# A change to a kernel

A Trainium2 kernel in raw Bass. Each change is traced through the code before it is run; then its result is given, and at the end why.

## The inputs

From the reference program:

~~~python
kernel_name = 'mk_lm_tower_d4_tok_ids512_r4_46eee4'
~~~

The reference program's inputs, by name, type and shape:

~~~text
x: int32 [2, 1024]
L0_tok_feature_table: float32 [121, 37]
L0_tok_special_embed: float32 [4, 128]
L0_tok_W1: float32 [37, 64]
L0_tok_b1: float32 [64]
L0_tok_W2: float32 [64, 128]
L0_tok_b2: float32 [128]
L0_attn_Wq: float32 [128, 128]
L0_attn_bq: float32 [128]
L0_attn_Wk: float32 [128, 128]
L0_attn_bk: float32 [128]
L0_attn_Wv: float32 [128, 128]
L0_attn_bv: float32 [128]
L0_ffn_fc1_w: float32 [512, 128]
L0_ffn_fc1_b: float32 [512]
L0_ffn_fc2_w: float32 [64, 512]
L0_ffn_fc2_b: float32 [64]
L1_attn_w_attn: float32 [128, 1544]
L1_attn_w_proj: float32 [512, 128]
L1_ffn_ln_g: float32 [128]
L1_ffn_ln_b: float32 [128]
L1_ffn_w_r: float32 [8, 128]
L1_ffn_b_r: float32 [8]
L1_ffn_W1: float32 [8, 128, 512]
L1_ffn_b1: float32 [8, 512]
L1_ffn_W2: float32 [8, 512, 128]
L1_ffn_b2: float32 [8, 128]
L2_attn_w_qkv: float32 [384, 128]
L2_attn_w_proj: float32 [128, 128]
L2_attn_b_proj: float32 [128]
L2_ffn_pos_w: float32 [128, 1, 3]
L2_ffn_pos_b: float32 [128]
L2_ffn_qkv_w: float32 [384, 128]
L2_ffn_qkv_b: float32 [384]
L2_ffn_wo_w: float32 [128, 128]
L2_ffn_wo_b: float32 [128]
L3_attn_Lambda_re: float32 [64]
L3_attn_Lambda_im: float32 [64]
L3_attn_B: float32 [64, 128, 2]
L3_attn_C: float32 [128, 64, 2]
L3_attn_D: float32 [128]
L3_attn_log_step: float32 [64]
L3_ffn_gate_w: float32 [128, 16]
L3_ffn_gate_b: float32 [16]
L3_ffn_shared_w1: float32 [128, 192]
L3_ffn_shared_b1: float32 [192]
L3_ffn_shared_w2: float32 [96, 128]
L3_ffn_shared_b2: float32 [128]
L3_ffn_shared_act: float32 [5]
L3_ffn_expert_w1: float32 [16, 128, 192]
L3_ffn_expert_b1: float32 [16, 192]
L3_ffn_expert_w2: float32 [16, 96, 128]
L3_ffn_expert_b2: float32 [16, 128]
L3_ffn_expert_act: float32 [16, 5]
~~~

## The kernel

This version passes the check below. Parts that the changes do not touch are left out, as marked.

~~~python
from contextlib import ExitStack
import numpy as np
import concourse.bass as bass
from concourse import mybir
F32 = mybir.dt.float32
I32 = mybir.dt.int32
ACT = mybir.ActivationFunctionType
ALU = mybir.AluOpType
AX = mybir.AxisListType
P = 128
D = 128
B = 2
S = 1024
N = B * S
TILES = N // P
CH = S // P
BF16 = mybir.dt.bfloat16
VOC = 121
# ... lines 19 to 23 left out
    def sem(name):
        m.signals.append(nc.alloc_semaphore(prefix + name))
        return m.signals[-1]
# ... lines 27 to 68 left out
SCORE_UNITS = 10
SCORES = [("near", 0, 0), ("near", 1, 0), ("mid", 1, 0), ("near", 2, 0), ("far", 2, 0), ("far", 2, 1),
# ... lines 71 to 77 left out
        sem = signals(nc, m, f"{name}_")
# ... lines 79 to 130 left out
def load_stage(nc, m, w):
    with ExitStack() as ctx:
        def raw(name, shape, dt=F32):
            return ctx.enter_context(nc.sbuf_tensor(f"raw_{name}", shape, dt))
        sem = signals(nc, m, "")
# ... lines 136 to 178 left out
        def _(act):
            for i, (_, dst) in enumerate(jobs):
                act.wait_ge(turned, i + 1)
                r, c = dst.shape
                act.activation(dst, ps[0:r, i % 8, 0:c], ACT.Copy).then_inc(copied, 1)
# ... lines 184 to 193 left out
def stage_l0_tables(nc, m, w):
    with ExitStack() as ctx:
        def sb(name, shape, dt=F32):
            return ctx.enter_context(nc.sbuf_tensor(f"l0_{name}", shape, dt))
        sem = signals(nc, m, "l0_")
# ... lines 199 to 206 left out
        rden = sb("rden", [VOC, B])
# ... lines 208 to 218 left out
        SC = float(D) ** -0.5
# ... lines 220 to 250 left out
        def _(act):
            act.wait_ge(pe_step, 1)
            act.activation(featT[:, :], ps_a[0:37, 0:VOC], ACT.Copy).then_inc(act_step, 1)
            act.wait_ge(pe_step, 2)
            act.activation(m.w1f[:, :], ps_f[:, :], ACT.Copy).then_inc(act_step, 1)
# ... lines 256 to 260 left out
            act.activation(emb_nT[:, :], ps_e[:, 0:VOC], ACT.Copy).then_inc(act_step, 1)
# ... lines 262 to 266 left out
            for b in range(B):
                act.activation(prob[:, b, :], ps_s[0:VOC, b * VOC:(b + 1) * VOC], ACT.Exp, bias=nmx[:, b:b + 1],
                               scale=SC).then_inc(act_step, 1)
            act.wait_ge(pe_step, 12)
            act.activation(probT[:, :, :].rearrange("p b v -> p (b v)"), ps_f[0:VOC, 0:B * VOC], ACT.Copy).then_inc(act_step, 1)
# ... lines 272 to 338 left out
def stage_l0_ffn(nc, m, w):
    NP = N // 2
    with ExitStack() as ctx:
        def sb(name, shape, dt=F32):
            return ctx.enter_context(nc.sbuf_tensor(f"l0f_{name}", shape, dt))
        sem = signals(nc, m, "l0f_")
# ... lines 345 to 351 left out
        ps_o = ctx.enter_context(nc.psum_tensor("l0f_ps_o", [P, 2, BANK], F32))
        pairs_summed, pairs_copied = sem("pairs_summed"), sem("pairs_copied")
        hid_ready, hid_done, out_ready, out_done, dup = (sem(x) for x in ("hid_ready", "hid_done", "out_ready", "out_done", "dup"))
# ... lines 355 to 357 left out
        def _(pe):
# ... lines 359 to 379 left out
            for t in range(TILES):
# ... lines 381 to 387 left out
                if t % 4 == 3:
                    ins.then_inc(out_ready, 1)
        @block.scalar
        def _(act):
            for b in range(B):
                act.wait_ge(pairs_summed, b + 1)
                act.activation(sT[:, b * BANK:(b + 1) * BANK], ps_s[:, b, :], ACT.Copy).then_inc(pairs_copied, 1)
# ... lines 395 to 400 left out
        def _(dve):
# ... lines 402 to 404 left out
            dve.tensor_scalar(fc2_bd[:, :].rearrange("p (d two) -> p d two", two=2),
                              m.fc2_b[:, :].unsqueeze(2).broadcast_to([1, 64, 2]), 0.5, None, ALU.mult).then_inc(dup, 1)
# ... lines 407 to 409 left out
            for g in range(TILES // 4):
                dve.wait_ge(out_ready, g + 1)
                dve.tensor_copy(m.h[:, 4 * g:4 * g + 4, :], ps_o[:, g % 2, :].rearrange("p (t d) -> p t d", t=4)).then_inc(out_done, 1)
# ... lines 413 to 417 left out
        def sb(name, shape, dt=F32):
            return ctx.enter_context(nc.sbuf_tensor(f"l1_{name}", shape, dt))
# ... lines 420 to 428 left out
def l1_gates(nc, m, r):
    with ExitStack() as ctx:
        def sb(name, shape, dt=F32):
            return ctx.enter_context(nc.sbuf_tensor(f"l1g_{name}", shape, dt))
        sem = signals(nc, m, "l1g_")
# ... lines 434 to 469 left out
        def _(pool):
# ... lines 471 to 477 left out
            pool.tensor_copy(r.pick[:, :, :], rows[:, :].unsqueeze(2).broadcast_to([P, RET_H, P])).then_inc(picked, 1)
            pool.tensor_copy(r.pickquad[:, :, :].rearrange("p q (h x) -> p (q h) x", x=32),
                             rows[:, :].unsqueeze(2).broadcast_to([P, RET_H, 32])).then_inc(picked, 1)
        @block.scalar
        def _(act):
            act.wait_ge(dve_step, 2)
            act.activation(u[:, :], w1[:, :], ACT.Exp, scale=-1.0).then_inc(act_step, 1)
# ... lines 485 to 532 left out
def l1_heads(nc, m, r):
    FAR, MID, NEAR = 0, 1, 2
    RING = 3
    with ExitStack() as ctx:
        def sb(name, shape, dt=F32):
            return ctx.enter_context(nc.sbuf_tensor(f"l1h_{name}", shape, dt))
        sem = signals(nc, m, "l1h_")
# ... lines 540 to 546 left out
        rden = sb("rden", [P, 2 * P])
# ... lines 548 to 611 left out
        def _(pe):
# ... lines 613 to 668 left out
            def values(n, u):
# ... lines 670 to 676 left out
                last = u == SCORE_UNITS - 1 or SCORES[u + 1][1] != c
# ... lines 678 to 696 left out
        def _(dve):
# ... lines 698 to 742 left out
            def norm(n, c):
# ... lines 744 to 747 left out
                dve.tensor_scalar(rden[:, :], yps[:, 1, 0:2 * P], 1e-6, None, ALU.max).then_inc(den_step, 1)
                dve.wait_ge(den_step, 2 * (4 * n + c) + 1)
                dve.reciprocal(rden[:, :], rden[:, :]).then_inc(den_step, 1)
                dve.wait_ge(den_step, 2 * (4 * n + c) + 2)
                dve.tensor_tensor(yT[:, c % 2, :, :], yps[:, 0, :].rearrange("p (z t) -> p z t", z=2),
                                  rden[:, :].unsqueeze(1).broadcast_to([P, 2, 2 * P]), ALU.mult).then_inc(normed, 1)
            def out(n, c, bank):
# ... lines 755 to 757 left out
                hh = m.h[:, (n // 2) * CH + 2 * c:(n // 2) * CH + 2 * c + 2, :]
                dve.tensor_tensor(hh, hh, bank[:, 0:256].rearrange("p (e d) -> p e d", e=2), ALU.add).then_inc(added, 1)
# ... lines 760 to 771 left out
        def _(act):
            aux_at = [0]
            def scores(n, u):
# ... lines 775 to 779 left out
                act.activation(score[:, job % RING, :, 0:width], work[:, :, 0:width], ACT.Square, scale=float(RET_D) ** -0.5).then_inc(squared, 1)
            def fade_(n, k, bank):
# ... lines 782 to 788 left out
                def past(level, a, width, ref):
                    return act.activation(fade[:, level, t0 + a:t0 + a + width], bank[:, a:a + width], ACT.Exp, bias=down[:, ref:ref + 1],
                                          scale=0.5)
                if k == 2:
                    act.activation(fade[:, FAR, 0:BANK], bank, ACT.Exp, bias=up[:, 3:4], scale=-0.5).then_inc(fade_ready, 1)
# ... lines 794 to 850 left out
        def sb(x, shape, dt=F32):
            return ctx.enter_context(nc.sbuf_tensor(f"{name}_{x}", shape, dt))
        sem = signals(nc, m, f"{name}_")
# ... lines 854 to 905 left out
def l1_experts(nc, m, r):
# ... lines 907 to 909 left out
    with ExitStack() as ctx:
        def sb(name, shape, dt=F32):
            return ctx.enter_context(nc.sbuf_tensor(f"l1e_{name}", shape, dt))
        sem = signals(nc, m, "l1e_")
# ... lines 914 to 940 left out
        def _(sp):
            def load(n):
# ... lines 943 to 945 left out
                sp.dma_start(w1[:, n % STAGES, :], r.W1_dram[bass.ds(e, 1), :, :].rearrange("e p f -> p (e f)")).then_inc(w1_in[n % STAGES], 16)
            def rows(n):
                if n % NB == 0:
                    sp.wait_ge(scattered[n // NB], 16 * 2 * CH)
# ... lines 950 to 962 left out
        def _(pool):
            def scatter(b, t, k):
                pool.indirect_dma_start(rows_dram[b], bass.IndirectOffsetOnAxis(r.slot[:, k, b * CH + t:b * CH + t + 1], axis=0),
                                        r.hn[:, b * CH + t, :], None).then_inc(scattered[b], 16)
            def gather(b, t, k):
                pool.indirect_dma_start(back[:, b, t, k, :], None, outs_dram[b],
                                        bass.IndirectOffsetOnAxis(r.slot[:, k, b * CH + t:b * CH + t + 1], axis=0)).then_inc(gathered[b][t // 2], 16)
            def stage(n):
# ... lines 971 to 974 left out
                pool.tensor_copy(w2[:, n % STAGES, :].unsqueeze(1), w2_all[:, bass.ds(e, 1), :]).then_inc(w2_staged, 1)
# ... lines 976 to 1045 left out
        def _(act):
            def flip(n):
# ... lines 1048 to 1050 left out
                act.activation(xT[:, n % 2, :], ps_x[:, n % 2, 0:P], ACT.Identity, bias=r.ln_b[:, 0:1], scale=r.ln_g[:, 0:1]).then_inc(xT_ready, 1)
# ... lines 1052 to 1061 left out
            for g in range(4):
                act.wait_ge(gates_turned, g + 1)
                act.activation(gT[:, g * BANK:(g + 1) * BANK], banks[g], ACT.Copy).then_inc(gates_in, 1)
# ... lines 1065 to 1075 left out
        def _(dve):
            def bias(n):
# ... lines 1078 to 1081 left out
                dve.tensor_tensor(pre[:, n % 2, :, :], ps_u[:, n % 2, :].rearrange("p (c s) -> p c s", c=4),
                                  b1[:, n % STAGES, :].unsqueeze(2).broadcast_to([P, 4, P]), ALU.add).then_inc(pre_ready, 1)
# ... lines 1084 to 1088 left out
            def combine(b, t):
                hh = m.h[:, b * CH + t, :]
                for k in range(2):
                    dve.scalar_tensor_tensor(hh, back[:, b, t, k, :], r.share[:, k, b * CH + t:b * CH + t + 1], hh,
                                             ALU.mult, ALU.add).then_inc(h_step, 1)
                    dve.wait_ge(h_step, 2 * (b * CH + t) + k + 1)
            dve.tensor_tensor(m.h[:, :, :], m.h[:, :, :], m.xn[:, :, :], ALU.add).then_inc(xn_added, 1)
            dve.wait_ge(xn_added, 1)
            for g in range(4):
                dve.wait_ge(bias_ready, g + 1)
                hh = m.h[:, 4 * g:4 * g + 4, :]
                dve.tensor_tensor(hh, hh, ps_b[:, g % 2, :].rearrange("p (t d) -> p t d", t=4), ALU.add).then_inc(bias_added, 1)
# ... lines 1101 to 1115 left out
def stage_l1_ffn(nc, m, w):
    with ExitStack() as ctx:
        def sb(name, shape, dt=F32):
            return ctx.enter_context(nc.sbuf_tensor(f"l1f_{name}", shape, dt))
# ... lines 1120 to 1132 left out
        with nc.Block() as block:
# ... lines 1134 to 1137 left out
            def _(sp):
# ... lines 1139 to 1142 left out
                for b in range(B):
                    sp.dma_start(r.rows_dram[b].rearrange("(n p) d -> p n d", p=P),
                                 zero[:, :].unsqueeze(1).broadcast_to([P, L1_BLOCKS, D])).then_inc(r.s_cleared, 16)
# ... lines 1146 to 1155 left out
def stage_l2_attn(nc, m, w):
    H, HW, ROLL = 8, 16, 32
    GROUPS = TILES // 4
    with ExitStack() as ctx:
        def sb(name, shape, dt=F32):
            return ctx.enter_context(nc.sbuf_tensor(f"l2_{name}", shape, dt))
        sem = signals(nc, m, "l2_")
# ... lines 1163 to 1174 left out
        oT = sb("oT", [P, S])
# ... lines 1176 to 1179 left out
        ps_t = ctx.enter_context(nc.psum_tensor("l2_ps_t", [P, BANK], F32))
# ... lines 1181 to 1183 left out
        o_ready, o_turned, oT_in, spread, y_in, regrouped, yT_in, out_ready, out_used = (
            sem(x) for x in ("o_ready", "o_turned", "oT_in", "spread", "y_in", "regrouped", "yT_in", "out_ready", "out_used"))
# ... lines 1186 to 1191 left out
        def _(pe):
# ... lines 1193 to 1204 left out
            for g in range(GROUPS):
                b = g // 2
                pe.wait_ge(o_ready, g + 1)
                if g >= 1:
                    pe.wait_ge(oT_in, g)
                for t in range(4):
                    ins = pe.transpose(ps_t[:, t * P:(t + 1) * P], o[:, g % 2, t, :], m.ident)
                ins.then_inc(o_turned, 1)
# ... lines 1213 to 1216 left out
                pe.wait_ge(oT_in, g + 1)
                if b >= 1:
                    pe.wait_ge(out_used, 2 * b)
# ... lines 1220 to 1227 left out
                for half in range(2):
# ... lines 1229 to 1232 left out
                    ins.then_inc(out_ready, 1)
        @block.scalar
        def _(act):
            def fetch_qkv(g):
                act.wait_ge(qkv_ready, g + 1)
                act.activation(qkv[:, g % 3, :, :], ps_q[:, :, 0:3 * D], ACT.Copy).then_inc(qkv_in, 1)
# ... lines 1239 to 1242 left out
            for g in range(GROUPS):
                b = g // 2
                act.wait_ge(normed, g + 1)
                act.activation(e[:, :, :, :], s[:, :, :, :], ACT.Exp, scale=float(HW) ** -0.5).then_inc(exps, 1)
                act.wait_ge(o_turned, g + 1)
                if g % 2 == 0:
# ... lines 1249 to 1251 left out
                    act.activation(oT[:, 0:BANK - ROLL], ps_t[:, ROLL:BANK], ACT.Copy).then_inc(oT_in, 1)
                else:
                    act.activation(oT[:, BANK - ROLL:S - ROLL], ps_t[:, :], ACT.Copy).then_inc(oT_in, 1)
# ... lines 1255 to 1265 left out
                for half in range(2):
                    act.activation(to[:, 0:15, 4 * half:4 * half + 4, :], of[:, half, 0:15, :, :], ACT.Copy)
                    place = (to[:, 15, 0:4, :] if half == 0 else yT[:, 0:ROLL].rearrange("p (h r) -> p h r", r=8))
# ... lines 1269 to 1271 left out
        def _(pool):
            def products(g):
                pool.wait_ge(qkv_in, g + 1)
                for t in range(4):
                    if g >= 1:
                        pool.wait_ge(qk_used, 4 * (g - 1) + t + 1)
                    q = qkv[:, g % 3, t, 0:D].rearrange("p (h d) -> p h d", h=H).unsqueeze(2).broadcast_to([P, H, H, HW])
                    k = qkv[:, g % 3, t, D:2 * D].rearrange("p (h d) -> p h d", h=H).unsqueeze(1).broadcast_to([P, H, H, HW])
                    pool.tensor_tensor(qk[:, t, :, :, :], q, k, ALU.mult).then_inc(qk_ready, 1)
            products(0)
            for g in range(GROUPS):
# ... lines 1283 to 1285 left out
                if g >= 1:
                    pool.wait_ge(o_ready, g)
# ... lines 1288 to 1290 left out
        def _(dve):
            def add(b):
                for half in range(2):
                    dve.wait_ge(out_ready, 2 * b + half + 1)
                    hh = m.h[:, b * CH + 4 * half:b * CH + 4 * half + 4, :]
                    dve.tensor_tensor(hh, hh, ps_y[:, half, :].rearrange("p (t d) -> p t d", t=4), ALU.add).then_inc(out_used, 1)
            for g in range(GROUPS):
# ... lines 1298 to 1303 left out
                wide_mx = mx1.unsqueeze(2).broadcast_to([P, 4 * H, H])
# ... lines 1305 to 1313 left out
                dve.reciprocal(mx1, mx1).then_inc(dve_step, 1)
# ... lines 1315 to 1322 left out
                if g >= 2:
                    dve.wait_ge(o_turned, g - 1)
# ... lines 1325 to 1328 left out
                ins.then_inc(o_ready, 1)
                dve.wait_ge(o_ready, g + 1)
            add(B - 1)
TOPK = 16
TH, TW = 8, 16
def stage_l2_ffn(nc, m, w):
    layernorm(nc, m, "ln_l2f", m.h, m.xn, m.xnT)
    with ExitStack() as ctx:
        def sb(name, shape, dt=F32):
            return ctx.enter_context(nc.sbuf_tensor(f"t_{name}", shape, dt))
        r = Core()
        r.xc = sb("xc", [P, N])
        r.v = sb("v", [P, TILES, TH, TW + 1])
# ... lines 1342 to 1346 left out
def topk_prepare(nc, m, r, w):
    with ExitStack() as ctx:
        def sb(name, shape, dt=F32):
            return ctx.enter_context(nc.sbuf_tensor(f"tp_{name}", shape, dt))
        sem = signals(nc, m, "tp_")
# ... lines 1352 to 1366 left out
        def _(pool):
            pool.memset(r.v[:, :, :, TW:TW + 1], 1.0)
# ... lines 1369 to 1372 left out
            for kind in range(2):
                pool.tensor_copy(r.wpad[:, kind, :, :].rearrange("p g (h x) -> p (g h) x", x=32)[:, :, 0:TW],
                                 m.wqkv3[:, kind, :].rearrange("p (gh d) -> p gh d", d=TW)).then_inc(pool_step, 1)
                pool.tensor_copy(brow[:, kind, :, :].rearrange("p g (h x) -> p (g h) x", x=32)[:, :, 0:TW],
                                 r.qkvb[:, kind * D:(kind + 1) * D].rearrange("p (gh d) -> p gh d", d=TW)).then_inc(pool_step, 1)
        @block.tensor
        def _(pe):
# ... lines 1380 to 1384 left out
            for t in range(CH):
# ... lines 1386 to 1390 left out
        def _(act):
            for t in range(CH):
                act.wait_ge(v_ready, t + 1)
                act.activation(r.v[:, t, :, 0:TW], ps_v[:, t % 2, 0:D].rearrange("p (h d) -> p h d", h=TH), ACT.Copy).then_inc(v_done, 1)
        @block.vector
        def _(dve):
# ... lines 1397 to 1404 left out
            for b in range(B):
                a, z = b * S, (b + 1) * S
                link(dve.tensor_scalar(r.xc[:, a:z], m.xnT[:, a:z], mid, posb[:, 0:1], ALU.mult, ALU.add))
                link(dve.scalar_tensor_tensor(r.xc[:, a + 1:z], m.xnT[:, a:z - 1], posw[:, 0:1], r.xc[:, a + 1:z], ALU.mult, ALU.add))
                link(dve.scalar_tensor_tensor(r.xc[:, a:z - 1], m.xnT[:, a + 1:z], posw[:, 2:3], r.xc[:, a:z - 1], ALU.mult, ALU.add))
            dve.wait_ge(b_ready, 1)
            dve.tensor_copy(r.bpad[:, :, :].rearrange("p a b -> p (a b)"), ps_b[:, 0:4])
def topk_attend(nc, m, r):
    SC = float(D) ** -0.5
    PAIR, FIRST, AHEAD = 2 * TH, 8, 4
    KEPT = 4
    nc.disable_value_cache = True
    with ExitStack() as ctx:
        def sb(name, shape, dt=F32):
            return ctx.enter_context(nc.sbuf_tensor(f"ta_{name}", shape, dt))
        sem = signals(nc, m, "ta_")
        qT, kT = sb("qT", [P, 2, N]), sb("kT", [P, 2, N])
        vseq = sb("vseq", [P, CH, TH, 2 * TW])
        qz = sb("qz", [P, 2, TH, P])
# ... lines 1424 to 1432 stand in the diff
        ps_o = ctx.enter_context(nc.psum_tensor("ta_ps_o", [P, BANK], F32))
        ps_p = ctx.enter_context(nc.psum_tensor("ta_ps_p", [P, BANK], F32))
        proj_ready, proj_done, q_in, v_in = sem("proj_ready"), sem("proj_done"), sem("q_in"), sem("v_in")
        late_ready, late_done, late_v_ready, late_v_done = sem("late_ready"), sem("late_done"), sem("late_v_ready"), sem("late_v_done")
# ... lines 1437 to 1445 stand in the diff
            at = Core()
            at.pair, at.item0, at.tile0 = pair, pair * PAIR, pair * 2
            at.key0 = [(pair + k) // (PAIRS // B) * S for k in range(2)]
            if not isinstance(pair, int):
                at.item0, at.tile0 = eng.snap(at.item0), eng.snap(at.tile0)
                if eng is nc.tensor:
                    at.key0 = [eng.snap(x) for x in at.key0]
            return at
        def steps(eng, step):
            for i in range(FIRST):
                step(place(eng, 0), i, False)
            with eng.Fori(0, PAIRS - 1) as pair:
                at = place(eng, pair)
                for i in range(FIRST, PAIR + FIRST):
                    step(at, i, False)
            for i in range(FIRST, PAIR + FIRST):
                step(place(eng, PAIRS - 1), i, True)
        def projected(seq, k):
            kind, grp, half = [(0, 0, 0), (0, 1, 0), (1, 0, 0), (1, 0, 1), (1, 1, 0), (1, 1, 1), (0, 0, 1), (0, 1, 1)][k]
            tokens = slice(seq * S + half * BANK, seq * S + (half + 1) * BANK)
            return kind, grp, tokens
        start_banks = [ps_t[:, 0:BANK], ps_t[:, BANK:2 * BANK], ps_o[:, :], ps_p[:, :]]
        @block.tensor
        def _(pe):
            def project(seq, k, bank):
                kind, grp, tokens = projected(seq, k)
                return pe.matmul(bank, r.wpad[:, kind, grp, :], r.xc[:, tokens], start=True, stop=True)
            def logits(at, i):
                h, odd, n = i % TH, (i // TH) % 2, at.item0 + i
                grp = h // 4
                if h == 0:
                    pe.wait_ge(q_in, at.tile0 + (i // TH + 1))
                pe.wait_ge(s_free, n + 1)
                for half in range(2):
                    ins = pe.matmul(ps_s[:, i % 2, half * BANK:(half + 1) * BANK], qz[:, odd, h, :],
                                    kT[:, grp, bass.ds(at.key0[i // PAIR] + half * BANK, BANK)], start=True, stop=True)
                ins.then_inc(s_ready, 1)
            def step(at, i, last):
                h, n = i % TH, at.item0 + i
                if i < FIRST:
# ... lines 1486 to 1503 stand in the diff
                    pe.matmul(ps_p[:, 0:P], m.one[0:1, :], r.wo_b[:, :], start=False, stop=True).then_inc(out_ready, 1)
                if i < PAIR or not last:
                    pe.wait_ge(kept, n + (KEPT + 1))
                    for j in range(CH):
                        ins = pe.transpose(ps_t[:, j * P:(j + 1) * P], ex[:, i % 4, j * P:(j + 1) * P], m.ident)
                    ins.then_inc(turned, 1)
                if i < FIRST and i % 2 == 0:
                    if i >= 2:
                        pe.wait_ge(late_v_done, i // 2)
                    for k in range(2):
                        t, out = slice(S + (i + k) * P, S + (i + k + 1) * P), ps_o[:, (2 + k) * P:(3 + k) * P]
                        pe.matmul(out, r.xc[:, t], m.wqkv3[:, 2, :], start=True, stop=False)
                        ins = pe.matmul(out, m.one[0:1, :], r.qkvb[:, 2 * D:3 * D], start=False, stop=True)
                    ins.then_inc(late_v_ready, 1)
# ... lines 1518 to 1532 stand in the diff
                    pe.wait_ge(late_done, FIRST)
            for k in range(8):
                if k >= 4:
                    pe.wait_ge(proj_done, k - 3)
                project(0, k, start_banks[k % 4]).then_inc(proj_ready, 1)
            pe.wait_ge(proj_done, 8)
            for i in range(AHEAD):
                logits(place(pe, 0), i)
            steps(pe, step)
        @block.scalar
        def _(act):
            def fetch_values(tile):
                act.activation(vseq[:, :, :, 0:TW + 1], r.v[:, bass.ds(tile, CH), :, :], ACT.Copy).then_inc(v_in, 1)
            def copy_projection(seq, k, bank):
# ... lines 1547 to 1558 stand in the diff
                    all_exp(at, i + 1)
                if i < PAIR or not last:
                    act.wait_ge(left_ready, n + 1)
                    act.activation(left[:, i % 4, :], left[:, i % 4, :], ACT.Exp, bias=ntop[:, i % 4:i % 4 + 1], scale=SC).then_inc(left_exp, 1)
# ... lines 1563 to 1573 stand in the diff
                if i < FIRST and i % 2 == 1:
                    act.wait_ge(late_v_ready, i // 2 + 1)
                    act.activation(r.v[:, CH + i - 1:CH + i + 1, :, 0:TW],
                                   ps_o[:, 2 * P:4 * P].rearrange("p (t h d) -> p t h d", t=2, h=TH), ACT.Copy).then_inc(late_v_done, 1)
                if i == FIRST - 1:
                    act.wait_ge(late_v_done, FIRST // 2)
                if i == PAIR and not last:
                    act.wait_ge(values_done, at.tile0 + 2)
                    act.nop(nofuse=True)
                    fetch_values((at.pair + 1) // (PAIRS // B) * CH)
            act.activation(prime[:, :], m.pid, ACT.Exp, scale=-1.0)
            act.sem_inc(s_free, 2)
            act.sem_inc(acc_out, 1)
            for k in range(8):
                act.wait_ge(proj_ready, k + 1)
# ... lines 1589 to 1595 stand in the diff
            def query(at, tile_rel):
                for grp in range(2):
                    ins = pool.tensor_tensor(qz[:, tile_rel % 2, 4 * grp:4 * grp + 4, :],
                                             qT[:, grp, bass.ds(at.pair * (2 * P) + tile_rel * P, P)].unsqueeze(1).broadcast_to([P, 4, P]),
                                             m.quarter.unsqueeze(2).broadcast_to([P, 4, P]), ALU.mult)
                ins.then_inc(q_in, 1)
            def step(at, i, last):
# ... lines 1603 to 1614 stand in the diff
            steps(pool, step)
        @block.vector
        def _(dve):
            def first_max(at, i):
                dve.wait_ge(s_ready, at.item0 + (i + 1))
                dve.nop(nofuse=True)
# ... lines 1621 to 1627 stand in the diff
            def second_max(at, i):
                dve.wait_ge(first_out, at.item0 + (i + 1))
                dve.nop(nofuse=True)
                dve.max(top[:, i % 2, 1, :], left[:, i % 4, :]).then_inc(max_done[1], 1)
            def second_replace(at, i):
                dve.wait_ge(max_done[1], at.item0 + (i + 1))
# ... lines 1634 to 1640 stand in the diff
                if here:
                    second_max(at, i)
                if more:
# ... lines 1644 to 1663 stand in the diff
SSM_ST = 64
def ssm_memory(nc, m, ctx):
    def sb(name, shape, dt=F32):
        return ctx.enter_context(nc.sbuf_tensor(f"l3_{name}", shape, dt))
    r = Core()
    r.w1, r.w2, r.v1, r.v2, r.dd = (sb(x, [P, P]) for x in ("w1", "w2", "v1", "v2", "dd"))
    r.cos, r.sin, r.fade = sb("cos", [P, S]), sb("sin", [P, S]), sb("fade", [P, 1])
    m.ssm = r
def stage_l3_attn(nc, m, w):
    layernorm(nc, m, "ln_l3a", m.h, m.xn, m.xnT)
    ssm_run(nc, m, m.ssm)
def ssm_prepare(nc, m, r, w, sp_loads, act_loads, w_first, w_turn):
    ST = SSM_ST
    with ExitStack() as ctx:
        def sb(name, shape, dt=F32):
            return ctx.enter_context(nc.sbuf_tensor(f"l3p_{name}", shape, dt))
        small = sb("small", [P, 32])
        r.B, r.C, r.D = sb("B", [ST, D, 2]), sb("C", [P, ST, 2]), sb("D", [P, 1])
# ... lines 1682 to 1685 left out
        tmp = sb("tmp", [P, 2, S // 2])
# ... lines 1687 to 1691 left out
        sem = signals(nc, m, "l3p_")
# ... lines 1693 to 1713 left out
        def _(act):
# ... lines 1715 to 1719 left out
            act.activation(r.fade[:, :], r.par[:, 0:1], ACT.Exp, scale=v["step"]).then_inc(act_step, 1)
# ... lines 1721 to 1724 left out
            act.activation(r.w1[:, :], ps_b[:, 0:P], ACT.Copy)
            act.activation(r.w2[:, 0:ST], ps_b[:, ST:2 * ST], ACT.Copy)
            act.activation(r.w2[:, ST:P], ps_b[:, 0:ST], ACT.Copy, scale=-1.0)
            act.activation(r.v1[:, :], ps_c[:, 0:P], ACT.Copy)
            act.activation(r.v2[:, :], ps_c[:, P:2 * P], ACT.Copy)
# ... lines 1730 to 1748 left out
        def _(dve):
# ... lines 1750 to 1765 left out
            link(dve.reciprocal(v["den"], v["den"]))
# ... lines 1767 to 1796 left out
def ssm_run(nc, m, r):
    JOBS = N // BANK
    with ExitStack() as ctx:
        def sb(name, shape, dt=F32):
            return ctx.enter_context(nc.sbuf_tensor(f"l3r_{name}", shape, dt))
        sem = signals(nc, m, "l3r_")
# ... lines 1803 to 1806 left out
        ps_o = ctx.enter_context(nc.psum_tensor("l3r_ps_o", [P, 2, BANK], F32))
        bu_ready, bu_used, z_ready, y_ready, u_ready, v_ready, out_ready, out_used = (
            sem(k) for k in ("bu_ready", "bu_used", "z_ready", "y_ready", "u_ready", "v_ready", "out_ready", "out_used"))
        block = ctx.enter_context(nc.Block())
        @block.tensor
        def _(pe):
            def drive(j):
                if j >= 2:
                    pe.wait_ge(bu_used, j - 1)
                pe.matmul(ps_1[:, j % 2, :], r.w1[:, :], m.xnT[:, j * BANK:(j + 1) * BANK], start=True, stop=True)
                pe.matmul(ps_2[:, j % 2, :], r.w2[:, :], m.xnT[:, j * BANK:(j + 1) * BANK], start=True, stop=True).then_inc(bu_ready, 1)
            drive(0)
            for j in range(JOBS):
# ... lines 1820 to 1823 left out
                if j >= 2:
                    pe.wait_ge(out_used, j - 1)
# ... lines 1826 to 1830 left out
                ins.then_inc(out_ready, 1)
        @block.vector
        def _(dve):
            def add(j):
                dve.wait_ge(out_ready, j + 1)
                hh = m.h[:, 4 * j:4 * j + 4, :]
                dve.tensor_tensor(hh, hh, ps_o[:, j % 2, :].rearrange("p (t d) -> p t d", t=4), ALU.add).then_inc(out_used, 1)
            for j in range(JOBS):
# ... lines 1839 to 1849 left out
                if j >= 2:
                    dve.wait_ge(out_ready, j - 1)
# ... lines 1852 to 1856 left out
        def _(pool):
            for j in range(JOBS):
                k, c = j % 2, slice((j % 2) * BANK, (j % 2 + 1) * BANK)
                pool.wait_ge(y_ready, j + 1)
                if j >= 2:
                    pool.wait_ge(out_ready, j - 1)
                pool.tensor_tensor(v[:, k, :], y[:, j, :], r.sin[:, c], ALU.mult).then_inc(v_ready, 1)
L3_E, L3_I = 16, 96
def stage_l3_ffn(nc, m, w):
    G = L3_E + 1
    with ExitStack() as ctx:
        def sb(name, shape, dt=F32):
            return ctx.enter_context(nc.sbuf_tensor(f"l3f_{name}", shape, dt))
# ... lines 1870 to 1877 left out
        sem = signals(nc, m, "l3f_")
        r.s_router, r.n_router = sem("router"), 32
        r.s_par, r.n_par = sem("par"), 64
        with nc.Block() as block:
            @block.sync
            def _(sp):
                sp.dma_start(r.gate_w[:, :], w["L3_ffn_gate_w"]).then_inc(r.s_router, 16)
                sp.dma_start(r.b_r[:, :], row(w["L3_ffn_gate_b"])).then_inc(r.s_router, 16)
                sp.dma_start(r.raw_act[:, 0:L3_E, :], w["L3_ffn_expert_act"].rearrange("(o e) a -> o e a", o=1)
                             .broadcast_to([P, L3_E, 5])).then_inc(r.s_par, 16)
                sp.dma_start(r.raw_act[:, L3_E, :], row(w["L3_ffn_shared_act"]).broadcast_to([P, 5])).then_inc(r.s_par, 16)
# ... lines 1889 to 1894 left out
def l3_expert_scalars(nc, m, r):
    G = L3_E + 1
    with ExitStack() as ctx:
        size, ex = (ctx.enter_context(nc.sbuf_tensor(f"l3s_{x}", [P, G, 2], F32)) for x in ("size", "ex"))
        ps = ctx.enter_context(nc.psum_tensor("l3s_ps", [P, BANK], F32))
        sem = signals(nc, m, "l3s_")
# ... lines 1901 to 1910 left out
        def _(act):
            act.wait_ge(dve_step, 1)
            act.activation(ex[:, :, :], size[:, :, :], ACT.Exp, scale=-1.0).then_inc(act_step, 1)
# ... lines 1914 to 1916 left out
        def _(dve):
# ... lines 1918 to 1930 left out
            shift = r.raw_act[:, :, 2]
# ... lines 1932 to 1937 left out
def l3_experts(nc, m, r, w):
# ... lines 1939 to 1941 left out
    with ExitStack() as ctx:
        def sb(name, shape, dt=F32):
            return ctx.enter_context(nc.sbuf_tensor(f"l3e_{name}", shape, dt))
        sem = signals(nc, m, "l3e_")
# ... lines 1946 to 1980 left out
        def _(pe):
# ... lines 1982 to 2000 left out
            for signal in (u_ready, down_ready):
                pe.sem_inc(signal, FROM)
# ... lines 2003 to 2026 left out
        def _(act):
            def fetch(it, u):
# ... lines 2029 to 2031 left out
                act.activation(gate[:, g, :], ps_g[0:L3_I, u % 2, :], ACT.Identity, bias=r.bias[:, 0, bass.ds(e, 1)]).then_inc(g_out, 1)
                act.wait_ge(u_ready, FROM + n + 1)
                act.nop(nofuse=True)
                act.activation(up_[:, g, :], ps_u[0:L3_I, u % 2, :], ACT.Identity, bias=r.bias[:, 1, bass.ds(e, 1)]).then_inc(u_out, 1)
            def sigmoid(it, u):
# ... lines 2037 to 2039 left out
                act.activation(sig[:, g, :], gate[:, g, :], ACT.Sigmoid, scale=r.raw_act[0:L3_I, bass.ds(e, 1), 0]).then_inc(sig_ready, 1)
            act.activation(prime[:, :], m.pid, ACT.Sigmoid)
            for g in range(4):
                act.wait_ge(gates_turned, g + 1)
                act.activation(gT[:, g * BANK:(g + 1) * BANK], gates_banks[g], ACT.Copy).then_inc(gates_in, 1)
# ... lines 2045 to 2067 left out
        def _(dve):
# ... lines 2069 to 2075 left out
            def add(it, u):
# ... lines 2077 to 2079 left out
                for t in range(4):
                    hh = m.h[:, 4 * g + t, :]
# ... lines 2082 to 2087 left out
            for g in range(4):
                dve.wait_ge(bias_ready, g + 1)
                hh = m.h[:, 4 * g:4 * g + 4, :]
                dve.tensor_tensor(hh, hh, ps_d[:, g % 2, :].rearrange("p (t d) -> p t d", t=4), ALU.add).then_inc(bias_added, 1)
            dve.wait_ge(gates_scaled, 1)
            dve.wait_ge(bias_added, 4)
            dve.sem_inc(down_free, 2)
# ... lines 2095 to 2103 left out
def slots(nc, m, r, name, E, blocks, scale=None):
    with ExitStack() as ctx:
        def sb(x, shape, dt=F32):
            return ctx.enter_context(nc.sbuf_tensor(f"{name}_{x}", shape, dt))
        sem = signals(nc, m, f"{name}_")
# ... lines 2109 to 2115 left out
        ps_t = ctx.enter_context(nc.psum_tensor(f"{name}_ps_t", [P, BANK], F32))
# ... lines 2117 to 2120 left out
        def _(pe):
            pe.wait_ge(dve_step, 1)
            pe.matmul(ps_t[:, 0:TILES * E], m.one, kept[:, :, :].rearrange("p t e -> p (t e)"), start=True, stop=True).then_inc(ranked, 1)
# ... lines 2124 to 2172 left out
    def sb(name, shape, dt=F32):
        return ctx.enter_context(nc.sbuf_tensor(name, shape, dt))
    m.consts = sb("consts", [P, sum(CONST_COLS.values())])
    at, part = 0, {}
# ... lines 2177 to 2181 left out
    m.quarter, m.order, m.before, m.firsts = part["quarter"], part["order"], part["before"], part["firsts"]
    m.h, m.xn, m.xnT = sb("h", [P, TILES, D]), sb("xn", [P, TILES, D]), sb("xnT", [P, N])
# ... lines 2184 to 2193 left out
    def sb(name, shape, dt=F32):
        return ctx.enter_context(nc.sbuf_tensor(name, shape, dt))
# ... lines 2196 to 2245 left out
~~~

## The check

Each version is built for the chip and then run in the instruction-level simulator with its race detector on. The run must end, and the outputs must be finite and agree with the reference within bounds. A version can fail by a data race, a semaphore race, a deadlock, NaN or inf, wrong values, a read of memory that it has not written, or a refusal by the build. The simulator fills memory that was never written with NaN and refuses most reads of bytes that still belong to an earlier tile. The race detector takes semaphore waits and drains, with what follows from them, as order. Queue order serves between TensorE's matmuls and transposes, except in the row-tile case below; on another engine it does not order a compute instruction's write after an earlier compute instruction's read, whatever the distance. It also counts as data races, when nothing orders them, two engines on one PSUM bank and 32-partition quadrant, reads included; two matmuls from different row tiles of one tiling mode into one bank and quadrant; and two Pool instructions in which different Q7 cores both read or both write the same 16 partitions, the cores being counted from each operand's start partition. A wait on an engine's compute instruction covers its earlier compute instructions. Most reads of SBUF or PSUM bytes last written under another tensor's name are refused, padding included.

## Change 1, to the kernel above

~~~diff
--- before.py
+++ after.py
@@ -1424,9 +1424,11 @@
         top, ntop = sb("top", [P, 2, 2, 8]), sb("ntop", [P, 4])
         left = sb("left", [P, 4, S])
         ex = sb("ex", [P, 4, S])
-        exT = sb("exT", [P, 2, CH, P])
+        exT = [t.rearrange("p (k j q) -> p k j q", j=CH, q=P)[:, k] for t in (sb("exT", [P, 4 * S])[:, :], m.xnT[:, :],
+               m.xn[:, :, :].rearrange("p t d -> p (t d)")) for k in range(t.shape[1] // S)]
         acc = sb("acc", [P, 2, P])
-        rden, o, oT = sb("rden", [P, TH]), sb("o", [P, D]), sb("oT", [P, D])
+        rden = sb("rden", [P, TH])
+        accT, o, oT, out = sb("accT", [P, 2 * P]), sb("o", [P, D]), sb("oT", [P, D]), sb("out", [P, D])
         prime = sb("prime", [P, 1])
         ps_s = ctx.enter_context(nc.psum_tensor("ta_ps_s", [P, 2, S], F32))
         ps_t = ctx.enter_context(nc.psum_tensor("ta_ps_t", [P, S], F32))
@@ -1437,9 +1439,10 @@
         max_done = [sem("first_max"), sem("second_max")]
         s_ready, s_free, first_out, left_ready, left_exp, kept, turned, exT_in = (
             sem(x) for x in ("s_ready", "s_free", "first_out", "left_ready", "left_exp", "kept", "turned", "exT_in"))
-        acc_out, acc_turned = sem("acc_out"), sem("acc_turned")
-        values_done, rden_ready, o_ready, o_turned, oT_in, out_ready, out_used = (
-            sem(x) for x in ("values_done", "rden_ready", "o_ready", "o_turned", "oT_in", "out_ready", "out_used"))
+        acc_out, acc_turned, accT_in, shifted, rden_ready = (
+            sem(x) for x in ("acc_out", "acc_turned", "accT_in", "shifted", "rden_ready"))
+        values_done, o_ready, o_turned, oT_in, out_ready, out_in, out_used = (
+            sem(x) for x in ("values_done", "o_ready", "o_turned", "oT_in", "out_ready", "out_in", "out_used"))
         block = ctx.enter_context(nc.Block())
         PAIRS = TILES // 2
         def place(eng, pair):
@@ -1486,18 +1489,18 @@
                     if i >= 1:
                         pe.wait_ge(late_done, i)
                     project(1, i, ps_p[:, :]).then_inc(late_ready, 1)
-                if i >= TH and h == 1:
+                if i >= TH and h == 2:
                     tile = at.tile0 + (i // TH - 1)
                     pe.wait_ge(acc_out, tile + 2)
                     pe.wait_ge(out_used, tile + 1)
                     for grp in range(2):
                         ins = pe.transpose(ps_p[:, grp * P:(grp + 1) * P], acc[:, grp, :], m.ident)
                     ins.then_inc(acc_turned, 1)
-                if i >= TH and h == 4:
+                if i >= TH and h == 5:
                     tile = at.tile0 + (i // TH - 1)
                     pe.wait_ge(o_ready, tile + 1)
                     pe.transpose(ps_p[:, 0:P], o[:, :], m.ident).then_inc(o_turned, 1)
-                if i >= TH and h == 5:
+                if i >= TH and h == 6:
                     tile = at.tile0 + (i // TH - 1)
                     pe.wait_ge(oT_in, tile + 1)
                     pe.matmul(ps_p[:, 0:P], oT[:, :], m.wo[:, :], start=True, stop=False)
@@ -1518,15 +1521,17 @@
                 if i + AHEAD < PAIR or not last:
                     logits(at, i + AHEAD)
                 if i < PAIR or not last:
-                    pe.wait_ge(exT_in, n + 1)
                     if i % PAIR == 0:
                         pe.wait_ge(v_in, at.pair + (i // PAIR + 2))
-                    if h == 0:
-                        pe.wait_ge(acc_out, at.tile0 + (i // TH + 1))
-                    a, grp = 32 * (h % 4), h // 4
-                    for j in range(CH):
-                        ins = pe.matmul(ps_o[a:a + 2 * TW, grp * P:(grp + 1) * P], vseq[:, j, h, :], exT[:, i % 2, j, :],
-                                        start=(j == 0), stop=(j == CH - 1))
+                    if h % 4 == 3:
+                        pe.wait_ge(exT_in, n + 1)
+                        if h == 3:
+                            pe.wait_ge(acc_out, at.tile0 + (i // TH + 1))
+                        grp = h // 4
+                        for j in range(CH):
+                            for q in range(4):
+                                ins = pe.matmul(ps_o[32 * q:32 * q + 2 * TW, grp * P:(grp + 1) * P], vseq[:, j, 4 * grp + q, :],
+                                                exT[(i - 3 + q) % 8][:, j, :], start=(j == 0), stop=(j == CH - 1))
                     if h == TH - 1:
                         ins.then_inc(values_done, 1)
                 if i == FIRST - 1:
@@ -1547,12 +1552,16 @@
                 kind, grp, tokens = projected(seq, k)
                 return act.activation((qT, kT)[kind][:, grp, tokens], bank, ACT.Identity, bias=r.bpad[:, kind, grp:grp + 1])
             def all_exp(at, i):
+                act.wait_ge(shifted, at.item0 + (i + 1))
                 act.wait_ge(first_out, at.item0 + (i + 1))
                 act.nop(nofuse=True)
                 act.activation(ex[:, i % 4, :], ps_s[:, i % 2, :], ACT.Exp, bias=ntop[:, i % 4:i % 4 + 1], scale=SC).then_inc(s_free, 1)
+            def shift(at, i):
+                act.wait_ge(max_done[0], at.item0 + (i + 1))
+                act.activation(ntop[:, i % 4:i % 4 + 1], top[:, i % 2, 0, 0:1], ACT.Copy, scale=-SC).then_inc(shifted, 1)
             def turn(at, i):
                 act.wait_ge(turned, at.item0 + (i + 1))
-                act.activation(exT[:, i % 2, :, :].rearrange("p j q -> p (j q)"), ps_t[:, :], ACT.Copy).then_inc(exT_in, 1)
+                act.activation(exT[i % 8].rearrange("p j q -> p (j q)"), ps_t[:, :], ACT.Copy).then_inc(exT_in, 1)
             def step(at, i, last):
                 h, n = i % TH, at.item0 + i
                 if i + 1 < PAIR or not last:
@@ -1563,11 +1572,19 @@
                 if i >= TH and h == 1:
                     act.wait_ge(values_done, at.tile0 + i // TH)
                     act.activation(acc[:, :, :].rearrange("p g q -> p (g q)"), ps_o[:, 0:2 * P], ACT.Copy).then_inc(acc_out, 1)
+                if i >= TH and h == 2:
+                    act.wait_ge(acc_turned, at.tile0 + i // TH)
+                    act.activation(accT[:, :], ps_p[:, 0:2 * P], ACT.Copy).then_inc(accT_in, 1)
                 if i >= TH and h == 5:
                     act.wait_ge(o_turned, at.tile0 + i // TH)
                     act.activation(oT[:, :], ps_p[:, 0:P], ACT.Copy).then_inc(oT_in, 1)
+                if i >= TH and h == 6:
+                    act.wait_ge(out_ready, at.tile0 + i // TH)
+                    act.activation(out[:, :], ps_p[:, 0:P], ACT.Copy).then_inc(out_in, 1)
                 if 1 <= i <= PAIR or (i > PAIR and not last):
                     turn(at, i - 1)
+                if i + 2 < PAIR or not last:
+                    shift(at, i + 2)
                 if i < FIRST:
                     act.wait_ge(late_ready, i + 1)
                     copy_projection(1, i, ps_p[:, :]).then_inc(late_done, 1)
@@ -1589,7 +1606,9 @@
                 copy_projection(0, k, start_banks[k % 4]).then_inc(proj_done, 1)
             act.wait_ge(v_in, 1)
             fetch_values(0)
+            shift(place(act, 0), 0)
             all_exp(place(act, 0), 0)
+            shift(place(act, 0), 1)
             steps(act, step)
         @block.gpsimd
         def _(pool):
@@ -1603,12 +1622,25 @@
                 if i < PAIR or not last:
                     pool.wait_ge(left_exp, at.item0 + (i + 1))
                     pool.tensor_tensor(ex[:, i % 4, :], ex[:, i % 4, :], left[:, i % 4, :], ALU.subtract).then_inc(kept, 1)
+                h = i % TH
+                if i >= TH and h == 3:
+                    tile = at.tile0 + (i // TH - 1)
+                    by_head = accT[:, :].rearrange("p (h d) -> p h d", h=TH)
+                    pool.wait_ge(rden_ready, tile + 1)
+                    pool.tensor_tensor(o[:, :].rearrange("p (h d) -> p h d", h=TH), by_head[:, :, 0:TW],
+                                       rden[:, :].unsqueeze(2).broadcast_to([P, TH, TW]), ALU.mult).then_inc(o_ready, 1)
+                if i >= TH and h == 7:
+                    tile = at.tile0 + (i // TH - 1)
+                    pool.wait_ge(out_in, tile + 1)
+                    hh = m.h[:, bass.ds(tile, 1), :]
+                    pool.tensor_tensor(hh, hh, out[:, :].unsqueeze(1), ALU.add).then_inc(out_used, 1)
                 if i % TH == 2 and (i < TH or not last):
                     query(at, i // TH + 1)
                 if i == FIRST - 1:
                     pool.wait_ge(late_done, FIRST)
             pool.memset(vseq[:, :, :, :], 0.0).then_inc(v_in, 1)
             pool.sem_inc(kept, KEPT)
+            pool.sem_inc(out_used, 1)
             pool.wait_ge(proj_done, 2)
             query(place(pool, 0), 0)
             pool.wait_ge(proj_done, 8)
@@ -1621,7 +1653,6 @@
                 dve.max(top[:, i % 2, 0, :], ps_s[:, i % 2, :]).then_inc(max_done[0], 1)
             def first_replace(at, i):
                 dve.wait_ge(max_done[0], at.item0 + (i + 1))
-                dve.tensor_scalar(ntop[:, i % 4:i % 4 + 1], top[:, i % 2, 0, 0:1], -SC, None, ALU.mult)
                 dve.wait_ge(kept, at.item0 + (i + 1))
                 dve.nop(nofuse=True)
                 dve.match_replace(left[:, i % 4, :], top[:, i % 2, 0, :], ps_s[:, i % 2, :], -BIG).then_inc(first_out, 1)
@@ -1634,7 +1665,6 @@
                 dve.nop(nofuse=True)
                 dve.match_replace(left[:, i % 4, :], top[:, i % 2, 1, :], left[:, i % 4, :], -BIG).then_inc(left_ready, 1)
             def step(at, i, last):
-                h = i % TH
                 more, here = i + 1 < PAIR or not last, i < PAIR or not last
                 if more:
                     first_max(at, i + 1)
@@ -1644,20 +1674,10 @@
                     first_replace(at, i + 1)
                 if here:
                     second_replace(at, i)
-                if i >= TH and h == 3:
+                if i >= TH and i % TH == 3:
                     tile = at.tile0 + (i // TH - 1)
-                    out = ps_p[:, 0:2 * P].rearrange("p (h d) -> p h d", h=TH)
-                    dve.wait_ge(acc_turned, tile + 1)
-                    dve.reciprocal(rden[:, :], out[:, :, TW]).then_inc(rden_ready, 1)
-                    dve.wait_ge(rden_ready, tile + 1)
-                    dve.tensor_tensor(o[:, :].rearrange("p (h d) -> p h d", h=TH), out[:, :, 0:TW],
-                                      rden[:, :].unsqueeze(2).broadcast_to([P, TH, TW]), ALU.mult).then_inc(o_ready, 1)
-                if i >= TH and h == 7:
-                    tile = at.tile0 + (i // TH - 1)
-                    dve.wait_ge(out_ready, tile + 1)
-                    hh = m.h[:, bass.ds(tile, 1), :]
-                    dve.tensor_tensor(hh, hh, ps_p[:, 0:P].unsqueeze(1), ALU.add).then_inc(out_used, 1)
-            dve.sem_inc(out_used, 1)
+                    dve.wait_ge(accT_in, tile + 1)
+                    dve.reciprocal(rden[:, :], accT[:, :].rearrange("p (h d) -> p h d", h=TH)[:, :, TW]).then_inc(rden_ready, 1)
             first_max(place(dve, 0), 0)
             first_replace(place(dve, 0), 0)
             steps(dve, step)
~~~

### Trace

1. Hunks in order.
- Buffers: `exT` goes from `[P, 2, CH, P]` to a list of 8 views: 4 in the tensor `exT [P, 4*S]`, 2 in `m.xnT`, 2 in `m.xn`. New: `accT [P, 2*P]`, `out [P, D]`.
- Semaphores: `accT_in`, `shifted`, `out_in` are new.
- PE: `acc` transpose moves to h == 2, `o` transpose to h == 5, output matmul to h == 6 (all `ps_p`).
- PE values: run only at `h % 4 == 3`, four heads at once into four quadrants of `ps_o`. The wait on `exT_in` moves inside that branch.
- ACT: `shift` writes `ntop`; `turn` writes `exT[i % 8]`; new copies `ps_p` to `accT` (h == 2) and to `out` (h == 6); prologue gets `shift` 0 and 1.
- Pool: division into `o` (h == 3), add into `m.h` (h == 7), and the initial `out_used` increment.
- DVE: loses `ntop`, the multiply and the add; keeps `reciprocal`, now from `accT`.

2. Constants. TH = 8, so PAIR = 16, FIRST = 8, PAIRS = 8. The prologue runs i = 0..7, then each pair body runs 8..23. The list has 4 + 2 + 2 = 8 views, and i % 8 indexes it. At h = 3 and h = 7, `(i - 3 + q) % 8` gives slots 0..3 and 4..7, which hold the four heads in order. The indices are right.

3. Are `m.xn` and `m.xnT` free? Late projections read `r.xc` and `m.wqkv3`, and the `m.h` add does not use them. `topk_prepare` is the printed reader of `m.xnT`, and its part is a separate function. Both are written and read under their own names. Growth is 8 KiB + 1 KiB + 0.5 KiB per partition; a total cannot be formed from the printed lines.

4. `shift`. ACT step i issues `shift(i + 2)`, waiting for `max_done[0]` at i + 3, which comes from `first_max(i + 2)` in DVE step i + 1. Can that stall? Its logits were issued in PE step i - 2 and need `s_free` >= i + 3, hence `all_exp(i)`, from ACT step i - 1. No cycle.
- Counts: 0 and 1 before the steps, 2..9 in the prologue, then 10 onward; the last pair stops at 15.
- Does it overwrite `ntop` too early? Slot (i + 2) % 4 was last read by `left_exp` of item i - 2. Before it, `turn(i - 1)` waits on `turned`, which follows `kept` and `left_exp` of i - 1. Closed.
- Does DVE overwrite `top` while ACT reads? `first_max(i + 2)` follows logits i + 2, which follow `all_exp(i)`, which has waited for `shifted` at i + 1. Closed.
- `Copy` with a scale of -SC on SBUF operands is an ordinary ACT operation.

5. Output chain for tile t. `acc_out` t + 2, then PE transposes into `ps_p`, `acc_turned`, ACT writes `accT`, `accT_in`, DVE writes `rden`, `rden_ready`, Pool writes `o`, `o_ready`, PE transposes into `ps_p`, `o_turned`, ACT writes `oT`, PE matmul, `out_ready`, ACT writes `out`, `out_in`, Pool adds, `out_used`.
- Each use of `ps_p` is separated by a semaphore. Reuse of `accT`, `rden` and `out` by tile t + 1 follows `pe.wait_ge(out_used, tile + 1)`. For tile 0 the needed 1 comes from `pool.sem_inc(out_used, 1)`.
- Pool touches only SBUF here, so the Trainium skill's rule that GpSimd has no PSUM access is kept. Its operands all start at partition 0, so cores match.

6. Stall check at h == 2 and h == 6. ACT waits for PE's step-i head. PE gets there after logits i + 3, needing `all_exp(i + 1)`, the first act of ACT step i. At h = 3, PE waits for `turn(i)` in ACT step i + 1; before it ACT needs `all_exp(i + 2)` and `left_exp(i + 1)`, whose logits were issued two PE steps earlier. No deadlock.

7. `ps_o`. The four interleaved groups lie in distinct 32-partition quadrants. By the Trainium skill's page on PSUM, the written-bit clearing of a start applies per bank and quadrant, so the groups do not clear each other; grp 0 has finished when grp 1 starts.
- Late values share this bank. ACT reads them at step 3, and the values of step 3 wait for `exT_in` 4, from `turn(3)` in ACT step 4, which covers the read. ACT's read at step 5 comes after `late_ready` 6, issued by PE after the values of step 3. Closed.
- ACT's `acc` read at h == 1 against the next write at h == 3: closed by `pe.wait_ge(acc_out, ...)`.

8. The removed per-item wait. `ps_t` is `[P, S]`, a single buffer of two banks. Every PE step writes all of it: `pe.transpose(ps_t[:, j * P:(j + 1) * P], ...)` after only `pe.wait_ge(kept, n + (KEPT + 1))`. ACT's `turn` reads all of `ps_t`. Previously `pe.wait_ge(exT_in, n + 1)` in every step put `turn(n)` before the transposes of n + 1. What orders them now at h = 0, 1, 2, 4, 5, 6?

9. Run items 0 and 1.
- PE step 0: transposes of item 0 increment `turned` to 1. The late values follow; logits 4 wait for `s_free` 5, that is `all_exp(2)`, the first act of ACT step 1; then `v_in` 2. As h = 0, no `exT_in` wait.
- PE step 1: `late_done` >= 1 is the copy of ACT step 0. Then `kept` >= 6: four initial plus Pool items 0 and 1. Item 1 on Pool needs `left_exp` >= 2.
- ACT step 1: `all_exp(2)`, then `left_exp` for item 1, then `turn(0)`, then `shift(3)`, then the late copy.

`left_exp` of item 1 stands before `turn(0)` on ACT, so its increment does not cover `turn(0)`. `late_done` 1 and `s_free` 5 are also earlier. The increments that follow `turn(0)` are `exT_in` 1, `shifted` 4, `late_done` 2 and later ones; PE does not wait for any of them before the transposes of item 1, and Pool's `kept` for item 1 does not depend on them.

10. Could DVE carry the order? Its work for item 1 feeds `left_ready` 2, which precedes `left_exp` of item 1 and so precedes `turn(0)`. It cannot. Thus the PE write of `ps_t` for item 1 and the ACT read in `turn(0)` are unordered, on the same two banks and all quadrants. The same holds for items 2 and 3; only after `h % 4 == 3` is the next item covered.

11. `exT` slots. `turn(i)` rewrites a slot used eight items earlier, after `turned` for i, which is behind those value matmuls on PE. Ordered.

12. Weighing. Shapes, slot indices, counts and the new output chain hold. The fault is the `exT_in` wait, now in only one step of four, while `ps_t` stayed single-buffered. The missing order is present on every schedule from item 1 onward. Values may well come out right in simulated timing, since ACT goes to `turn(0)` right after `left_exp` while Pool still subtracts, but a detector that counts semaphore order should report PE against ACT on `ps_t`. The forecast is a data race.

Verdict before the run: it fails with a data race (chance of passing: 4 in 100).

### Result

The version failed with a data race.

~~~text
PsumBankConflict: PSUM bank conflict (core 0): PE WRITE(ta_ps_t) and the earlier Activation READ(ta_ps_t) both use PSUM bank 4, partitions 0-31, and nothing orders them: the earlier instruction is Activation instruction #400 and engine PE is only synchronized with Activation instructions through #399.
Prior Instruction I-10576 : ACT Activation wait:S[ta_turned]>=1 out=[dt.float32@ta_exT_set:[[4096, 128], [1, 1024]]] in=[dt.float32@ta_ps_t_set:[[1024, 128], [1, 1024]], 0, 1, 0] func=ActivationFunctionType.Copy  update:S[ta_exT_in]++1
Current Instruction I-9280 :  PE Matmult wait:S[ta_kept]>=6 out=[dt.float32@ta_ps_t_set:[[1024, 128], [1, 128]]] in=[dt.float32@consts_set:[[2997, 128], [1, 128]], dt.float32@ta_ex_set+1024:[[4096, 128], [1, 128]]] start_tensor_calc=True stop_tensor_calc=True is_transpose=True tile_size=(128, 128) tile_position=(0, 0) 
~~~

## Trying a fix

Step 9 found it: Activation instruction #400 is `turn(0)` (`ta_turned`>=1) reading `ta_ps_t`, and the PE write behind `ta_kept`>=6 is item 1's transpose. A repair must order each `turn` before the next item's transposes, without restoring the old tail wait, which would block PE before h == 2.

~~~diff
--- before.py
+++ after.py
@@ -1507,4 +1507,6 @@
                     pe.matmul(ps_p[:, 0:P], m.one[0:1, :], r.wo_b[:, :], start=False, stop=True).then_inc(out_ready, 1)
                 if i < PAIR or not last:
+                    if i >= 1:
+                        pe.wait_ge(exT_in, n)
                     pe.wait_ge(kept, n + (KEPT + 1))
                     for j in range(CH):
~~~

`exT_in` at n counts `turn` of items 0 to n - 1, so every overwrite of `ps_t` follows its last read. The new risk is deadlock: ACT waits for `acc_turned`, `o_turned` and `out_ready` before `turn(i - 1)`, but PE issues those at the head of step i, ahead of the new wait. The h % 4 == 3 wait is unchanged. A hidden fault in the left-out lines or in the reuse of `m.xn` remains possible. Chance of passing: 85 in 100.

The patched version passed the check.

The run confirms the added wait and shows that it brings no deadlock in the simulator; the patched version was not run on a chip. The patch cures the fault and keeps the batched values and the eight views. It gives up the overlap of an item's transposes with the previous `turn`, which one `ps_t` cannot allow. That the old tail wait would block was read from the code, not run: at h == 1 PE would wait for `turn` of that item, which ACT issues in its step h == 2 behind the wait for `acc_turned`, and PE gives that increment only at the head of its own step h == 2.

## Why change 1 failed

The rule, from the check, is that accesses by two engines to one PSUM bank and 32-partition quadrant need order from semaphore waits or drains. Before the change, `pe.wait_ge(exT_in, n + 1)` in each values step gave it to `ps_t`.

A chip is exposed too (not run): the Trainium skill's PSUM page says such an overlap raises `PSUM_COLLISION` and that colliding reads mostly get wrong data, and an early transpose would also replace values not yet copied.

The trace in hindsight. The forecast was right, and step 9 decided it. At least three sentences are false, none of them deciding. The first is in step 8, "Every PE step writes all of it". The transposes stand under `if i < PAIR or not last`, so in the last pair steps 16 to 23 write nothing to `ps_t`; the fault at item 1 is untouched. In step 3, `topk_prepare` is not the only printed reader of `m.xnT`: `ssm_run` reads it too, after a `layernorm` call that is given it. In step 6, the logits of item i + 1 were issued three PE steps earlier, in step i - 3; two is right for item i + 2. Steps 9 and 10, which decide the case, hold. Step 3 leans on left-out lines for the space sum and the life of `m.xn` and `m.xnT`; the patched version, which keeps the eight views, settles both for the check. Step 12's "may well come out right" is a guess that no run shows.

To carry over. When a wait is moved or made rarer, list every other buffer it protected, here the single PSUM buffer that the same ACT copy reads. Check on which side of that read the remaining chain's increment stands.
